# A change to a kernel

A Trainium2 kernel in Tile for eight cores. Each change is traced through the code before it is run; then its result is given, and at the end why.

## The inputs

From the reference program:

~~~python
kernel_name = 'mk_adaln_d1_jaxref_r8_d82fc0'
~~~

The reference program's inputs, by name, type and shape, before any split over the cores:

~~~text
L0_attn_x: bfloat16 [8, 1024, 128]
L0_attn_W1: bfloat16 [128, 128]
L0_attn_b1: bfloat16 [128]
L0_attn_W2: bfloat16 [128, 16]
L0_attn_b2: bfloat16 [16]
L0_attn_W3: bfloat16 [128, 16]
L0_attn_b3: bfloat16 [16]
L0_attn_Wl1: bfloat16 [128, 128]
L0_attn_bl1: bfloat16 [128]
L0_attn_Wl2: bfloat16 [128, 128]
L0_attn_bl2: bfloat16 [128]
L0_attn_Wf1: bfloat16 [256, 128]
L0_attn_bf1: bfloat16 [128]
L0_attn_Wf2: bfloat16 [128, 128]
L0_attn_bf2: bfloat16 [128]
L0_attn_state_init: bfloat16 [1, 128, 16]
L0_attn_A: bfloat16 [128, 16]
L0_ffn_W1: bfloat16 [8, 128, 512]
L0_ffn_b1: bfloat16 [8, 512]
L0_ffn_W2: bfloat16 [8, 512, 128]
L0_ffn_b2: bfloat16 [8, 128]
L0_ffn_Wr: bfloat16 [128, 8]
L0_ffn_br: bfloat16 [8]
L0_c: bfloat16 [8, 128]
L0_wmod: bfloat16 [128, 768]
~~~

## The kernel

This version passes the check below.

~~~python
from concourse import bass, mybir
BF = mybir.dt.bfloat16
F16 = mybir.dt.float16
F32 = mybir.dt.float32
I32 = mybir.dt.int32
ACT = mybir.ActivationFunctionType
ALU = mybir.AluOpType
AX = mybir.AxisListType
ET = mybir.EngineType
NJ = 4
T = NJ * 128
TH = T // 2
POOL_PAIRS = ((0, 1, 2, 3, 4, 5, 6), (0, 1, 2, 3, 4, 5, 6, 7))
OUTS = {q: (q - 3,) for q in range(3, 19)}
OUTS[9], OUTS[10] = (6, 7), ()
NB = 11
def input_shard_spec():
    m = ("core_a", "core_b", "hbm")
    return {"L0_attn_x": (m, None, None), "L0_c": (m, None)}
def run(gen):
    while True:
        try:
            next(gen)
        except StopIteration as e:
            return e.value
def weave(main, fill, ratio, skip=0):
    res = [None, None]
    alive = [True, True]
    def step(k, g):
        if alive[k]:
            try:
                next(g)
            except StopIteration as e:
                res[k], alive[k] = e.value, False
    n, acc = 0, 0.0
    while alive[0]:
        step(0, main)
        n += 1
        if n > skip:
            acc += ratio
            while acc >= 1:
                step(1, fill)
                acc -= 1
    while alive[1]:
        step(1, fill)
    return res
def kernel(tc, ins, outs):
    nc = tc.nc
    out = outs[0]
    V, S, G, PE = nc.vector, nc.scalar, nc.gpsimd, nc.tensor
    P = lambda k: ins["L0_attn_" + k]
    F = lambda k: ins["L0_ffn_" + k]
    from contextlib import ExitStack
    with ExitStack() as st:
        cp = st.enter_context(tc.sbuf_pool(name="const", bufs=1))
        wp = st.enter_context(tc.sbuf_pool(name="work", bufs=2))
        pp = st.enter_context(tc.psum_pool(name="ps", bufs=1))
        st.enter_context(tc.manual_schedule(engines={ET.PE, ET.Activation, ET.DVE, ET.Pool, ET.SP}))
        def mm_tile(dt=F32, name="mm"):
            return pp.tile([128, 512], dt, name=name, tag="mm", bufs=3)
        def load(name, ap, shape, eng, dt=BF):
            t = cp.tile(shape, dt, name="w_" + name)
            eng.dma_start(out=t[:], in_=ap)
            return t
        colh = cp.tile([128, 6], BF, name="colh")
        nc.scalar.dma_start(out=colh[:, 0:1], in_=ins["L0_c"][:, :].rearrange("o k -> k o"))
        S.preload_act_table_set("natural_log_exp_and_others")
        xt_ = cp.tile([128, 8, 128], BF, name="x_in")
        xv = P("x")[0, :, :].rearrange("(p j) d -> p j d", j=8)
        nc.sync.dma_start(out=xt_[:, 0:4, :], in_=xv[:, 0:4, :])
        wmod = load("wmod", ins["L0_wmod"][:, :], [128, 768], nc.sync)
        Wl1 = load("Wl1", P("Wl1")[:, :], [128, 128], nc.sync)
        W1a = load("W1a", P("W1")[:, :], [128, 128], nc.sync)
        Wf2 = load("Wf2", P("Wf2")[:, :], [128, 128], nc.sync)
        Wl2 = load("Wl2", P("Wl2")[:, :], [128, 128], nc.sync)
        Wf1 = load("Wf1", P("Wf1")[:, :].rearrange("(a k) h -> k a h", a=2), [128, 2, 128], nc.sync)
        nc.sync.dma_start(out=xt_[:, 4:8, :], in_=xv[:, 4:8, :])
        io_f = cp.tile([128, 128], F32, name="io_f")
        G.iota(io_f[:], [[1, 128]], base=0, channel_multiplier=-1, allow_small_or_imprecise_dtypes=True)
        for i, k in ((1, "bl1"), (2, "bl2"), (3, "bf1"), (5, "b1")):
            nc.gpsimd.dma_start(out=colh[:, i:i + 1], in_=P(k)[:].unsqueeze(1))
        A = load("A", P("A")[:, :], [128, 16], nc.gpsimd)
        nc.gpsimd.dma_start(out=colh[:, 4:5], in_=P("bf2")[:].unsqueeze(1))
        Ar = load("Ar", P("A")[:, :].rearrange("(c e) n -> c (e n)", e=8), [16, 128], nc.gpsimd)
        h0r = load("h0", P("state_init")[0, :, :].rearrange("(c e) n -> c (e n)", e=8), [16, 128], nc.gpsimd)
        W3a = load("W3a", P("W3")[:, :], [128, 16], nc.gpsimd)
        W2a = load("W2a", P("W2")[:, :], [128, 16], nc.gpsimd)
        rows = cp.tile([2, 128], BF, name="rows")
        for i, k in enumerate(("b2", "b3")):
            nc.sync.dma_start(
                out=rows[i:i + 1, :].rearrange("o (a n) -> o a n", a=8),
                in_=P(k)[:].unsqueeze(0).unsqueeze(0).to_broadcast([1, 8, 16]))
        Wr = load("Wr", F("Wr")[:, :], [128, 8], nc.sync)
        br = load("br", F("br")[:].unsqueeze(0).to_broadcast([128, 8]), [128, 8], nc.sync)
        b1p = cp.tile([128, 512], BF, name="b1p")
        b2p = cp.tile([128, 128], BF, name="b2p")
        warm = cp.tile([128, 512], F16, name="warm")
        V.memset(warm[:], 0.0)
        eps = cp.tile([128, 1], F32, name="eps")
        V.memset(eps[:], 1e-5)
        identb = cp.tile([128, 128], BF, name="identb")
        V.tensor_scalar(identb[:], io_f[:], 0.0, None, op0=ALU.is_equal)
        ident = cp.tile([128, 128], F16, name="ident")
        V.tensor_scalar(ident[:], io_f[:], 0.0, None, op0=ALU.is_equal)
        eighth = cp.tile([128, 128], F16, name="eighth")
        V.memset(eighth[:], 0.125)
        wps = pp.tile([128, 512], F32, name="wps", tag="po", bufs=1)
        def heat(n):
            for _ in range(n):
                PE.matmul(wps[:], lhsT=warm[:, 0:128], rhs=warm[:], start=True, stop=True)
        io_j = cp.tile([128, 8], F32, name="io_j")
        G.iota(io_j[:], [[-16, 8]], base=0, channel_multiplier=1, allow_small_or_imprecise_dtypes=True)
        rev8 = cp.tile([128, 8], F32, name="rev8")
        G.iota(rev8[:], [[-1, 8]], base=8, channel_multiplier=0, allow_small_or_imprecise_dtypes=True)
        rev_p = cp.tile([128, 1], F32, name="rev_p")
        G.iota(rev_p[:], [[0, 1]], base=8, channel_multiplier=-1, allow_small_or_imprecise_dtypes=True)
        ones = cp.tile([128, 128], F16, name="ones")
        upper = cp.tile([128, 128], F16, name="upper")
        Lc = cp.tile([8, 2, 8], F16, name="Lc")
        io512 = cp.tile([128, T], F16, name="io512")
        slotid = cp.tile([128, NB], F32, name="slotid")
        iob = cp.tile([8, 3], F32, name="iob")
        iob128 = cp.tile([8, 3], F32, name="iob128")
        ioe = cp.tile([8, 8], F32, name="ioe")
        pidx = cp.tile([8, 1], F32, name="pidx")
        h2s = [cp.tile([128, T + 128], F16, name=f"h2s{i}") for i in range(2)]
        W1t = cp.tile([128, 8, 512], F16, name="W1t")
        fold = cp.tile([128, 128], F16, name="fold")
        sel = cp.tile([128, 8, 128], F16, name="sel")
        last = cp.tile([128, 1], F32, name="last")
        def consts_sort():
            def iota(ap, pat, base, cm):
                G.iota(ap, pat, base=base, channel_multiplier=cm, allow_small_or_imprecise_dtypes=True)
            lf = cp.tile([8, 2, 8], F32, name="lf")
            iota(lf[:], [[1, 2], [1, 8]], 0, -1)
            iota(io512[:], [[1, T]], 0, 0)
            iota(slotid[:], [[128, NB]], -1024, 1)
            iota(iob[:], [[1, 3]], 0, 0)
            iota(iob128[:], [[128, 3]], 128, 0)
            iota(ioe[:], [[1, 8]], 0, 0)
            iota(pidx[:], [[0, 1]], 0, 1)
            G.memset(ones[:], 1.0)
            for t in h2s:
                G.memset(t[:, T:T + 128], 0.0)
            io_p = cp.tile([128, 1], F32, name="io_p")
            iota(io_p[:], [[0, 1]], 0, 1)
            G.memset(sel[:], 0.0)
            G.tensor_copy(sel[:, :, 127:128], identb[:, 0:8].unsqueeze(2))
            V.tensor_scalar(last[:], io_p[:], 127.0, None, op0=ALU.is_equal)
            V.tensor_scalar(fold[:], ident[:], last[:], cb1, op0=ALU.subtract, op1=ALU.mult)
            V.tensor_copy(fold[:, 127:128], sb)
            V.tensor_scalar(Lc[:], lf[:], 0.0, None, op0=ALU.is_gt)
            V.tensor_scalar(upper[:], io_f[:], 0.0, None, op0=ALU.is_gt)
        def ln_stats(src, tag):
            bs = wp.tile([128, NJ, 6], F32, name="bs" + tag, tag="bs")
            mv = wp.tile([128, NJ, 2], F32, name="mv" + tag, tag="mv")
            for j in range(NJ):
                V.bn_stats(bs[:, j, :], src[:, j, :])
            for j in range(NJ):
                V.bn_aggr(mv[:, j, :], bs[:, j, :])
            return mv
        def ln_rstd(mv, tag):
            r = wp.tile([128, NJ], F32, name="r" + tag, tag="ln_r")
            lv = wp.tile([128, NJ], F32, name="lv" + tag, tag="lv")
            S.activation(lv[:], mv[:, :, 1], ACT.Ln, bias=eps[:])
            S.activation(r[:], lv[:], ACT.Exp, scale=-0.5)
            return r
        def ln_rstd_v(mv, tag):
            v = wp.tile([128, NJ], F32, name="v" + tag, tag="ln_v")
            V.tensor_scalar(v[:], mv[:, :, 1], 1e-5, None, op0=ALU.add)
            yi = wp.tile([128, NJ], I32, name="yi" + tag, tag="ln_yi")
            V.tensor_scalar(yi[:], v[:].bitcast(I32), 1, None, op0=ALU.logical_shift_right)
            V.tensor_scalar(yi[:], yi[:], -1.0, float(0x5F3759DF), op0=ALU.mult, op1=ALU.add)
            y = yi[:].bitcast(F32)
            t = wp.tile([128, NJ], F32, name="t" + tag, tag="ln_t")
            u = wp.tile([128, NJ], F32, name="u" + tag, tag="ln_u")
            r = wp.tile([128, NJ], F32, name="r" + tag, tag="ln_r")
            for src, dst, a, c in ((y, u, 1.0, -3.0), (u[:], r, 1 / 16, -0.75)):
                V.scalar_tensor_tensor(t[:], src, a, v[:], op0=ALU.mult, op1=ALU.mult)
                V.tensor_tensor(t[:], t[:], src, op=ALU.mult)
                V.scalar_tensor_tensor(dst[:], t[:], c, src, op0=ALU.add, op1=ALU.mult)
            return r
        def ln_apply(src, dst, mv, r, j):
            V.tensor_scalar(dst[:, j, :], src[:, j, :], mv[:, j, 0:1], r[:, j:j + 1],
                            op0=ALU.subtract, op1=ALU.mult)
        HV = [slice(0, TH), slice(TH, T)]
        class Ps:
            def __init__(self, split, dt=F32):
                self.t = [mm_tile(dt)]
                if split:
                    self.t.append(pp.tile([128, T], dt, name="z2", tag="z", bufs=4))
                self.parts = HV if split else [slice(0, T)]
            def items(self):
                return [(k, t[:, 0:h.stop - h.start], h) for k, (t, h) in enumerate(zip(self.t, self.parts))]
        def evac(dst, ps, bias, relu):
            for k, t, h in ps.items():
                if k == 1:
                    S.activation(dst[:, h], t, ACT.Relu if relu else ACT.Identity, bias=bias)
                elif relu:
                    V.tensor_scalar(dst[:, h], t, bias, 0.0, op0=ALU.add, op1=ALU.max)
                else:
                    V.tensor_scalar(dst[:, h], t, bias, None, op0=ALU.add)
        def mm(ps, lhsT, rhs, start=True, stop=True):
            for k, t, h in ps.items():
                PE.matmul(t, lhsT=lhsT, rhs=rhs[:, h], start=start, stop=stop)
        heat(9)
        xi0 = xt_[:, 0:NJ, :]
        col = cp.tile([128, 8], F32, name="col")
        V.tensor_copy(col[:, 0:1], colh[:, 0:1])
        cc, bl1, bl2, bf1, bf2, b1r = [col[:, i:i + 1] for i in range(6)]
        ce = cp.tile([128, 1], F32, name="ce")
        V.tensor_scalar(ce[:], cc, -1.0, 80.0, op0=ALU.mult, op1=ALU.min)
        S.activation(ce[:], ce[:], ACT.Exp)
        mvA = ln_stats(xi0, "a0")
        rA = ln_rstd(mvA, "a0")
        S.preload_act_table_set("exp_and_others")
        V.tensor_scalar(ce[:], ce[:], 1.0, None, op0=ALU.add)
        V.reciprocal(ce[:], ce[:])
        silu = cp.tile([128, 128], F16, name="silu")
        V.tensor_tensor(silu[:], ce[:].to_broadcast([128, 128]), cc.to_broadcast([128, 128]), op=ALU.mult)
        mps = mm_tile(F32, "mps")
        for k, m in enumerate((0, 1, 3, 4)):
            PE.matmul(mps[:, k:k + 1], lhsT=wmod[:, m * 128:(m + 1) * 128], rhs=silu[:, 0:1], start=True, stop=True,
                      skip_group_check=True)
        gps = mm_tile(F32, "gps")
        PE.matmul(gps[:, 0:128], lhsT=silu[:], rhs=wmod[:, 256:384], start=True, stop=True, skip_group_check=True)
        PE.matmul(gps[:, 128:256], lhsT=silu[:], rhs=wmod[:, 640:768], start=True, stop=True, skip_group_check=True)
        xnA = wp.tile([128, NJ, 128], F16, name="xnA", tag="xn")
        for j in range(NJ):
            ln_apply(xi0, xnA, mvA, rA, j)
        tpA = Ps(True, F16)
        for j in range(NJ):
            PE.transpose(tpA.t[j // 2][:, (j % 2) * 128:(j % 2) * 128 + 128], xnA[:, j, :], ident[:])
        modc = cp.tile([128, 2, 2], F32, name="modc")
        V.tensor_copy(modc[:, :, 0], mps[:, 0:4:2])
        V.tensor_scalar(modc[:, :, 1], mps[:, 1:4:2], 1.0, None, op0=ALU.add)
        sa, ca1, sb, cb1 = modc[:, 0, 0:1], modc[:, 0, 1:2], modc[:, 1, 0:1], modc[:, 1, 1:2]
        wT = mm_tile(BF, "wT")
        PE.transpose(wT[:, 0:128], Wf2[:], identb[:])
        Wf2T = cp.tile([128, 128], BF, name="Wf2T")
        W21 = cp.tile([128, 128], F16, name="W21")
        gs0 = cp.tile([128, 256], F32, name="gs0")
        b1c = cp.tile([128, 1], F32, name="b1c")
        gg = cp.tile([128, 256], F32, name="gg")
        ga_bc, gb_bc = gg[:, 0:128], gg[:, 128:256]
        diag_ga = cp.tile([128, 128], F16, name="diag_ga")
        H = cp.tile([128, 2, 16, 8], F16, name="H")
        sgn = cp.tile([128, 2, 16], F32, name="sgn")
        Zn = cp.tile([128, 128, 16], BF, name="Zn")
        Znf = Zn[:].rearrange("k j n -> k (j n)")
        W2rep = cp.tile([128, 128], BF, name="W2rep")
        W3rep = cp.tile([128, 128], BF, name="W3rep")
        na = cp.tile([128, 16], BF, name="na")
        def consts_z():
            a1 = cp.tile([128, 16], BF, name="a1")
            G.tensor_scalar(a1[:], A[:], 0.0, 2.0, op0=ALU.is_lt, op1=ALU.mult)
            G.tensor_scalar(a1[:], a1[:], -1.0, None, op0=ALU.add)
            G.tensor_tensor(na[:], a1[:], A[:], op=ALU.mult)
            for q in range(4):
                sl = slice(q * 32, q * 32 + 32)
                G.tensor_tensor(Zn[:, sl, :], identb[:, sl].unsqueeze(2).to_broadcast([128, 32, 16]),
                                na[:].unsqueeze(1).to_broadcast([128, 32, 16]), op=ALU.mult)
        def consts_w():
            G.tensor_copy(W3rep[:].rearrange("k (a n) -> k a n", a=8), W3a[:].unsqueeze(1).to_broadcast([128, 8, 16]))
            G.tensor_copy(W2rep[:].rearrange("k (a n) -> k a n", a=8), W2a[:].unsqueeze(1).to_broadcast([128, 8, 16]))
        rowc = cp.tile([128, 34], F32, name="rowc")
        b2c, b3c = rowc[:, 32:33], rowc[:, 33:34]
        def consts_p():
            cps = mm_tile(BF, "cps")
            PE.transpose(cps[:, 0:16], Ar[:], identb[0:16, 0:16])
            PE.transpose(cps[:, 16:32], h0r[:], identb[0:16, 0:16])
            PE.transpose(cps[:, 32:34], rows[:], identb[0:2, 0:2])
            S.activation(rowc[:], cps[:, 0:34], ACT.Copy)
        def consts_v():
            gsg = cp.tile([128, 256], F32, name="gsg")
            V.tensor_scalar(gsg[:], gs0[:], 0.0, 2.0, op0=ALU.is_ge, op1=ALU.mult)
            gab = cp.tile([128, 256], F32, name="gab")
            V.scalar_tensor_tensor(gab[:], gsg[:], -1.0, gs0[:], op0=ALU.add, op1=ALU.mult)
            V.tensor_scalar(gab[:], gab[:], 0.25, None, op0=ALU.max)
            V.scalar_tensor_tensor(gg[:], gsg[:], -1.0, gab[:], op0=ALU.add, op1=ALU.mult)
        def consts_g():
            G.tensor_scalar(sgn[:, 0, :], rowc[:, 0:16], 0.0, None, op0=ALU.is_ge)
            G.tensor_scalar(sgn[:, 1, :], rowc[:, 0:16], 0.0, None, op0=ALU.is_lt)
            mj0 = cp.tile([128, 8], F32, name="mj0")
            G.tensor_scalar(mj0[:], io_j[:], 0.0, None, op0=ALU.is_ge)
            maskj = cp.tile([128, 8], F32, name="maskj")
            G.tensor_scalar(maskj[:], io_j[:], 15.0, None, op0=ALU.is_le)
            G.tensor_tensor(maskj[:], maskj[:], mj0[:], op=ALU.mult)
            G.tensor_tensor(diag_ga[:], ident[:], ga_bc, op=ALU.mult)
            Hm = cp.tile([128, 16, 8], F32, name="Hm")
            G.tensor_tensor(Hm[:], rowc[:, 16:32].unsqueeze(2).to_broadcast([128, 16, 8]),
                            maskj[:].unsqueeze(1).to_broadcast([128, 16, 8]), op=ALU.mult)
            G.tensor_tensor(Hm[:], Hm[:], ga_bc.rearrange("p (c j) -> p c j", c=16), op=ALU.mult)
            G.tensor_tensor(H[:], Hm[:].unsqueeze(1).to_broadcast([128, 2, 16, 8]),
                            sgn[:].unsqueeze(3).to_broadcast([128, 2, 16, 8]), op=ALU.mult)
        def modulate(dst, tp, scale, bias):
            for k, t, h in tp.items():
                if k == 1:
                    S.activation(dst[:, h], t, ACT.Identity, bias=bias, scale=scale)
                else:
                    V.tensor_scalar(dst[:, h], t, scale, bias, op0=ALU.mult, op1=ALU.add)
        def front(i, box, tp, split, table, hooks=(), side=None):
            hT = wp.tile([128, T], F16, name="hT")
            modulate(hT, tp, ca1, sa)
            if split:
                V.tensor_copy(col[:, 1:6], colh[:, 1:6])
                S.activation(Wf2T[:], wT[:, 0:128], ACT.Copy)
                S.activation(gs0[:], gps[:, 0:256], ACT.Copy)
            yield
            ps = Ps(split)
            mm(ps, Wl1[:], hT)
            psf = Ps(split)
            mm(psf, Wf1[:, 0, :], hT, True, False)
            l1 = wp.tile([128, T], F16, name="l1")
            evac(l1, ps, bl1, True)
            yield
            ps = Ps(split)
            mm(ps, Wl2[:], l1)
            l2 = wp.tile([128, T], F16, name="l2")
            if table:
                for k, t, h in ps.items():
                    S.activation(l2[:, h], t, ACT.Tanh, bias=bl2)
                S.preload_act_table_set("natural_log_exp_and_others")
            else:
                yt = wp.tile([128, T], F32, name="yt")
                V.tensor_scalar(yt[:], ps.t[0][:], bl2, 40.0, op0=ALU.add, op1=ALU.min)
                yield
                next(side)
                yield
                S.activation(yt[:], yt[:], ACT.Exp, scale=2.0)
                S.activation(yt[:], yt[:], ACT.Ln, bias=1.0)
                yield
                S.activation(yt[:], yt[:], ACT.Exp, scale=-1.0)
                V.tensor_scalar(l2[:], yt[:], -2.0, 1.0, op0=ALU.mult, op1=ALU.add)
            for hook in hooks:
                hook()
            if split:
                w21 = mm_tile(F32, "w21")
                PE.matmul(w21[:, 0:128], lhsT=Wf2T[:], rhs=W1a[:], start=True, stop=True)
                b21 = mm_tile(F32, "b21")
                PE.matmul(b21[:, 0:1], lhsT=W1a[:], rhs=colh[:, 4:5], start=True, stop=True)
                V.tensor_copy(W21[:], w21[:, 0:128])
                V.tensor_tensor(b1c[:], b21[:, 0:1], b1r, op=ALU.add)
            yield
            mm(psf, Wf1[:, 1, :], l2, False, True)
            f1 = wp.tile([128, T], F16, name="f1")
            evac(f1, psf, bf1, True)
            yield
            ps = Ps(split)
            mm(ps, W21[:], f1)
            yc = wp.tile([128, T], F32, name="yc")
            ex = wp.tile([128, T], F32, name="ex")
            de = wp.tile([128, T], F16, name="de")
            for k, t, h in ps.items():
                V.tensor_scalar(yc[:, h], t, b1c[:], 30.0, op0=ALU.add, op1=ALU.min)
            if not split:
                yield
                next(side)
                yield
            for k, t, h in ps.items():
                S.activation(ex[:, h], yc[:, h], ACT.Exp)
            for k, t, h in ps.items():
                S.activation(yc[:, h], ex[:, h], ACT.Ln, bias=1.0)
            psx = mm_tile(F32, "psx")
            PE.matmul(psx[:], lhsT=Wf2[:], rhs=f1[:], start=True, stop=True)
            if not split:
                yield
            for k, t, h in ps.items():
                V.scalar_tensor_tensor(de[:, h], t, b1c[:], yc[:, h], op0=ALU.add, op1=ALU.max)
            xt = wp.tile([128, T], F16, name="xt")
            if split:
                S.activation(xt[:], psx[:], ACT.Identity, bias=bf2)
            else:
                V.tensor_scalar(xt[:], psx[:], bf2, None, op0=ALU.add)
            box["f"][i] = (de, xt)
            yield
        def front_c(i, box):
            de, xt = box["f"][i]
            psc = mm_tile(F32, "psc")
            PE.matmul(psc[:], lhsT=W3rep[:], rhs=xt[:], start=True, stop=True)
            Cr = box["C"][i] = wp.tile([128, T], F16, name="Cr")
            V.tensor_scalar(Cr[:], psc[:], b3c, None, op0=ALU.add)
        def front_q(i, box):
            de, xt = box["f"][i]
            psb = mm_tile(F32, "psb")
            PE.matmul(psb[:], lhsT=W2rep[:], rhs=xt[:], start=True, stop=True)
            CB = wp.tile([128, T], F16, name="CB")
            V.scalar_tensor_tensor(CB[:], psb[:], b2c, box["C"][i][:], op0=ALU.add, op1=ALU.mult)
            q = wp.tile([128, T], F16, name="q")
            V.tensor_tensor(q[:], xt[:], de[:], op=ALU.mult)
            yield
            pcb = mm_tile(F32, "pcb")
            PE.matmul(pcb[:], lhsT=eighth[:], rhs=CB[:], start=True, stop=True)
            qc = box["q"][i] = wp.tile([128, T], F16, name="qc")
            V.tensor_tensor(qc[:], pcb[:], q[:], op=ALU.mult)
            yield
        def attention(box):
            po, Es, gcs = {}, {}, {}
            def outs_(q):
                i, p = divmod(q, 8)
                if p == 0:
                    po[i] = pp.tile([128, NJ, 128], F32, name="po", tag="po", bufs=1)
                for k in range(2):
                    for s in range(2):
                        c = p * 2 + s
                        for j in range(NJ):
                            PE.matmul(po[i][:, j, c * 8:(c + 1) * 8], lhsT=gcs[q][k][:, s, j * 128:(j + 1) * 128],
                                      rhs=H[:, k, c, :], start=(c == 0 and j == 0 and k == 0), stop=False,
                                      skip_group_check=True)
                if p == 7:
                    for j in range(NJ):
                        PE.matmul(po[i][:, j, :], lhsT=box["q"][i][:, j * 128:(j + 1) * 128], rhs=diag_ga[:],
                                  start=False, stop=True, skip_group_check=True)
                    box["po"][i] = po[i]
            zs = {}
            def z_(q):
                i, p = divmod(q, 8)
                for s in range(2):
                    c = p * 2 + s
                    z = pp.tile([128, T], F32, name="z", tag="z", bufs=4)
                    PE.matmul(z[:], lhsT=Znf[:, c * 128:(c + 1) * 128], rhs=box["f"][i][0][:], start=True, stop=True)
                    zs[c + 16 * i] = z
            def weigh(q, k, src):
                i, p = divmod(q, 8)
                gc = wp.tile([128, 2, T], F16, name=f"gc{k}", bufs=5)
                eng = G if k == 0 and p in POOL_PAIRS[i] else V
                eng.tensor_tensor(gc[:], src[:], box["C"][i][:].unsqueeze(1).to_broadcast([128, 2, T]), op=ALU.mult)
                gcs.setdefault(q, {})[k] = gc
            z_(0)
            for q in range(16 + 3):
                if q == 15:
                    box["z"] = True
                if q + 1 < 16:
                    while box["f"][(q + 1) // 8] is None:
                        yield
                    z_(q + 1)
                if q < 16:
                    E = Es[q] = wp.tile([128, 2, T], F16, name="E", bufs=6)
                    for s in range(2):
                        S.activation(E[:, s, :], zs.pop(q * 2 + s)[:], ACT.Exp)
                yield
                if 1 <= q <= 16:
                    g = wp.tile([128, 2, T], F16, name="g", bufs=4)
                    S.activation(g[:], Es[q - 1][:], ACT.Exp, scale=-1.0, bias=1.0)
                    weigh(q - 1, 0, Es[q - 1])
                    weigh(q - 1, 1, g)
                for k in OUTS.get(q, ()):
                    outs_(k)
                yield
        def route(i, po):
            x2 = wp.tile([128, NJ, 128], F32, name="x2")
            V.tensor_tensor(x2[:], po[:], xt_[:, i * NJ:(i + 1) * NJ, :], op=ALU.add)
            mv = ln_stats(x2, "b")
            yield
            if i == 0:
                yield
                yield
                r = ln_rstd(mv, "b")
                yield
            else:
                r = ln_rstd_v(mv, "b")
            xn = wp.tile([128, NJ, 128], F16, name="xn2")
            for j in range(NJ):
                ln_apply(x2, xn, mv, r, j)
            yield
            tp = Ps(False, F16)
            for j in range(NJ):
                PE.transpose(tp.t[0][:, j * 128:(j + 1) * 128], xn[:, j, :], ident[:])
            G.memset(xn[:, :, 127:128], 1.0)
            h2T = wp.tile([128, T], F16, name="h2T")
            modulate(h2T, tp, cb1, sb)
            yield
            lp = mm_tile(F32, "lp")
            for j in range(NJ):
                PE.matmul(lp[:, j * 8:(j + 1) * 8], lhsT=h2T[:, j * 128:(j + 1) * 128], rhs=Wr[:], start=True, stop=True,
                          skip_group_check=True)
            yield
            lg = wp.tile([128, NJ, 8], F32, name="lg")
            V.tensor_tensor(lg[:], lp[:, 0:NJ * 8].rearrange("p (j e) -> p j e", j=NJ),
                            br[:].unsqueeze(1).to_broadcast([128, NJ, 8]), op=ALU.add)
            mx = wp.tile([128, NJ], F32, name="mx")
            V.tensor_reduce(mx[:], lg[:], axis=AX.X, op=ALU.max)
            V.tensor_tensor(lg[:], lg[:], mx[:].unsqueeze(2).to_broadcast([128, NJ, 8]), op=ALU.subtract)
            w8 = wp.tile([128, NJ, 8], F32, name="w8")
            r8 = rev8[:].unsqueeze(1).to_broadcast([128, NJ, 8])
            V.scalar_tensor_tensor(w8[:], lg[:], 0.0, r8, op0=ALU.is_ge, op1=ALU.mult)
            lab = wp.tile([128, NJ], F32, name="lab")
            V.tensor_reduce(lab[:], w8[:], axis=AX.X, op=ALU.max)
            labx = lab[:].unsqueeze(2).to_broadcast([128, NJ, 8])
            oh = wp.tile([128, NJ, 8], F16, name="oh")
            V.tensor_tensor(oh[:], w8[:], labx, op=ALU.is_equal)
            ol = wp.tile([128, NJ, 8], F16, name="ol")
            V.tensor_tensor(ol[:], labx, r8, op=ALU.is_gt)
            yield
            if i == 0:
                yield
            cn = mm_tile(F32, "cn")
            pl = cn[:, 0:64].rearrange("p (a j e) -> p a j e", a=2, j=NJ)
            def count(o, w, x):
                PE.matmul(o, lhsT=w, rhs=x, start=False, stop=False, skip_group_check=True)
            for a in range(2):
                PE.matmul(pl[:, a], lhsT=upper[:], rhs=oh[:], start=(a == 0), stop=False, skip_group_check=True)
            for k in range(1, NJ):
                for a in range(2):
                    count(pl[:, a, k:NJ, :], ones[:], oh[:, 0:NJ - k, :])
            for k in range(NJ):
                count(pl[:, 0], ones[:], ol[:, k, :].unsqueeze(1).to_broadcast([128, NJ, 8]))
            for k in range(NJ):
                count(cn[0:8, 64:65], oh[:, k, :], ones[:, 0:1])
            yield
            pr = wp.tile([128, 2, NJ, 8], F32, name="pr")
            V.tensor_tensor(pr[:], pl, oh[:].unsqueeze(1).to_broadcast([128, 2, NJ, 8]), op=ALU.mult)
            pos = wp.tile([128, 2, NJ], F32, name="pos")
            V.tensor_reduce(pos[:], pr[:], axis=AX.X, op=ALU.add)
            base = wp.tile([1, 8], I32, name="base")
            V.tensor_copy(base[:], cn[0:1, 0:8])
            perm = wp.tile([128, NJ, T], F16, name="perm")
            for j in range(NJ):
                V.tensor_scalar(perm[:, j, :], io512[:], pos[:, 0, j:j + 1], None, op0=ALU.is_equal)
            t3 = wp.tile([8, 3], F32, name="t3")
            V.tensor_tensor(t3[:], cn[0:8, 64:65].to_broadcast([8, 3]), iob128[:], op=ALU.is_gt)
            t1 = wp.tile([8, 1], F32, name="t1")
            V.tensor_reduce(t1[:], t3[:], axis=AX.X, op=ALU.add)
            t1h = wp.tile([8, 1], F16, name="t1h")
            V.tensor_copy(t1h[:], t1[:])
            yield
            if i == 0:
                yield
                yield
            xs = mm_tile(F32, "xs")
            for j in range(NJ):
                PE.matmul(xs[:], lhsT=xn[:, j, :], rhs=perm[:, j, :], start=(j == 0), stop=(j == NJ - 1))
            if i == 0:
                yield
                yield
                V.tensor_copy(h2s[i][:, 0:T], xs[:])
            else:
                V.tensor_copy(h2s[i][:, 0:TH], xs[:, 0:TH])
                S.activation(h2s[i][:, TH:T], xs[:, TH:T], ACT.Copy)
            PE.matmul(cn[:, 72:88], lhsT=t1h[:].to_broadcast([8, 128]), rhs=Lc[:], start=False, stop=True,
                      skip_group_check=True)
            ov = wp.tile([128, 2, 8], F32, name="ov")
            V.tensor_copy(ov[:], cn[:, 72:88].rearrange("p (a e) -> p a e", a=2))
            yield
            return dict(i=i, x2=x2, lg=lg, base=base, oh=oh, ov=ov, lab=lab, pos=pos)
        def places(rt):
            oh, ov, lab, pos = rt["oh"], rt["ov"], rt["lab"], rt["pos"]
            def total(x):
                for h in (4, 2, 1):
                    G.tensor_tensor(x[:, :, 0:h], x[:, :, 0:h], x[:, :, h:2 * h], op=ALU.add)
                return x[:, :, 0]
            c3 = wp.tile([8, 3, 8], F32, name="c3")
            for b in range(3):
                G.tensor_scalar(c3[:, b, :], ov[0:8, 1, :], float(b), None, op0=ALU.is_le)
            eb = total(c3)
            ebi = rt["ebi"] = wp.tile([1, 3], I32, name="ebi")
            G.tensor_scalar(ebi[:], eb[0:1, :], 7.0, None, op0=ALU.min)
            o3 = wp.tile([1, 3, 8], F32, name="o3")
            for b in range(3):
                G.tensor_scalar(o3[:, b, :], ioe[0:1, :], eb[0:1, b:b + 1], None, op0=ALU.is_equal)
            g8 = wp.tile([1, 8], F32, name="g8")
            G.tensor_scalar(g8[:], ov[0:1, 0, :], -128.0, None, op0=ALU.mult)
            bf = wp.tile([1, 8], F32, name="bf")
            G.tensor_copy(bf[:], rt["base"][:])
            G.tensor_tensor(g8[:], g8[:], bf[:], op=ALU.add)
            G.tensor_tensor(o3[:], o3[:], g8[:].unsqueeze(1).to_broadcast([1, 3, 8]), op=ALU.mult)
            sti = rt["sti"] = wp.tile([1, 3], I32, name="sti")
            stf = wp.tile([1, 3], F32, name="stf")
            G.tensor_tensor(stf[:], total(o3), iob128[0:1, :], op=ALU.add)
            G.tensor_scalar(sti[:], stf[:], float(T), None, op0=ALU.min)
            ohb = rt["ohb"] = wp.tile([128, 3], F16, name="ohb")
            G.memset(ohb[:], 0.0)
            G.tensor_scalar(ohb[0:8, :], eb, pidx[:], None, op0=ALU.is_equal)
            po_ = wp.tile([128, NJ, 8], F32, name="po_")
            G.tensor_tensor(po_[:], oh[:], ov[:, 0, :].unsqueeze(1).to_broadcast([128, NJ, 8]), op=ALU.mult)
            ovx = wp.tile([128, NJ], F32, name="ovx")
            G.tensor_tensor(ovx[:], total(po_), lab[:], op=ALU.add)
            G.tensor_scalar(ovx[:], ovx[:], -1.0, None, op0=ALU.add)
            isov = wp.tile([128, NJ], F32, name="isov")
            G.tensor_scalar(isov[:], pos[:, 1, :], 128.0, None, op0=ALU.is_ge)
            G.tensor_tensor(ovx[:], ovx[:], isov[:], op=ALU.mult)
            G.tensor_tensor(ovx[:], ovx[:], lab[:], op=ALU.subtract)
            G.tensor_scalar(ovx[:], ovx[:], 128.0, None, op0=ALU.mult)
            slot = wp.tile([128, NJ], F16, name="slot")
            G.tensor_tensor(slot[:], ovx[:], pos[:, 1, :], op=ALU.add)
            yield
            bp = mm_tile(F32, "bp")
            for j in range(NJ):
                PE.matmul(bp[:, j * 128:(j + 1) * 128], lhsT=slot[:, j:j + 1].to_broadcast([128, 128]), rhs=ident[:],
                          start=True, stop=True, skip_group_check=True)
            prow = wp.tile([128, T], F16, name="prow")
            S.activation(prow[:], bp[:], ACT.Copy)
            yield
            permT = rt["permT"] = wp.tile([128, NB, T], F16, name="permT")
            for b in range(NB):
                V.tensor_scalar(permT[:, b, :], prow[:], slotid[:, b:b + 1], None, op0=ALU.is_equal)
                if b % 2 == 1:
                    yield
            yield
        def gate_of(lg, by_tanh):
            u = wp.tile([128, NJ, 8], F32, name="u")
            if by_tanh:
                S.activation(u[:], lg[:], ACT.Tanh, scale=0.5)
                d = wp.tile([128, NJ, 8], F32, name="ud")
                V.tensor_scalar(d[:], u[:], -1.0, 1.0, op0=ALU.mult, op1=ALU.add)
                V.reciprocal(d[:], d[:])
                V.scalar_tensor_tensor(u[:], u[:], 1.0, d[:], op0=ALU.add, op1=ALU.mult)
            else:
                S.activation(u[:], lg[:], ACT.Exp)
            gate = wp.tile([128, NJ], F32, name="gate")
            V.tensor_reduce(gate[:], u[:], axis=AX.X, op=ALU.add)
            V.reciprocal(gate[:], gate[:])
            return gate
        def fold_weights():
            for e in range(8):
                wp_ = mm_tile(F32, "wf")
                PE.matmul(wp_[:], lhsT=fold[:], rhs=W1s[:, e, :], start=True, stop=False)
                PE.matmul(wp_[:], lhsT=sel[:, e, :], rhs=b1p[:], start=False, stop=True)
                V.tensor_copy(W1t[:, e, :], wp_[:])
                yield
        def get(t, hi, why):
            return list(nc.values_load_multi_w_load_instructions(t, engines=(ET.PE,), min_val=0, max_val=hi,
                                                                 skip_runtime_bounds_check_because=why)[1])
        def hot(rt, b):
            o = identb[:, b:b + 1] if b < 8 else rt["ohb"][:, b - 8:b - 7]
            return o.to_broadcast([128, 128])
        def weights(W, rt, b, cols):
            if b < 8:
                return W[:, b, cols]
            return W[:, bass.ds(rt["expert3"][b - 8], 1), cols].rearrange("k o f -> k (o f)")
        def l1_block(rt, b, ps):
            if b == 0:
                rt["first"] = get(rt["base"][:], T, "a count of the piece's tokens")
            if b == 8:
                rt["first"] += get(rt["sti"][:], T, "a place in the piece, or 128 to 384 for an empty block")
                rt["expert3"] = get(rt["ebi"][:], 7, "clamped to 7, a sum of comparisons")
            x = h2s[rt["i"]][:, bass.ds(rt["first"][b], 128)]
            for f in range(4):
                o = ps[:, f * 128:(f + 1) * 128]
                PE.matmul(o, lhsT=weights(W1t, rt, b, slice(f, 512, 4)), rhs=x, start=True, stop=True, skip_group_check=True)
        def gelu_block(rt, b, ps):
            hid = wp.tile([128, 512], F16, name="hid", bufs=6)
            S.activation(hid[:], ps[:], ACT.Gelu)
            rt.setdefault("hid", {})[b] = hid
        def l2_block(rt, b):
            if b % 4 == 0:
                rt["y"] = mm_tile(F32, "y")
            o = rt["y"][:, (b % 4) * 128:(b % 4) * 128 + 128]
            for f in range(4):
                PE.matmul(o, lhsT=rt["hid"][b][:, f * 128:(f + 1) * 128],
                          rhs=weights(W2s, rt, b, slice(f * 128, (f + 1) * 128)), start=(f == 0), stop=False,
                          skip_group_check=True)
            PE.matmul(o, lhsT=hot(rt, b), rhs=b2p[:], start=False, stop=True, skip_group_check=True)
            if b % 4 == 3 or b == NB - 1:
                n = (b % 4 + 1) * 128
                ys = wp.tile([128, 512], F16, name="ys", bufs=4)
                if rt["i"] == 0:
                    S.activation(ys[:, 0:n], rt["y"][:, 0:n], ACT.Copy)
                else:
                    V.tensor_copy(ys[:, 0:n], rt["y"][:, 0:n])
                rt.setdefault("ys", []).append(ys)
        def blocks(rt, pre):
            for b in range(NB + 2):
                if b < NB:
                    if b >= len(pre):
                        ps = pp.tile([128, T], F32, name="z", tag="z", bufs=4)
                        l1_block(rt, b, ps)
                        gelu_block(rt, b, ps)
                if b >= 2:
                    l2_block(rt, b - 2)
                yield
        def unsort(rt, gate, ob, eng, tag):
            gg_ = wp.tile([128, NJ, 128], F32, name="gg_")
            G.tensor_tensor(gg_[:], gb_bc.unsqueeze(1).to_broadcast([128, NJ, 128]),
                            gate[:].unsqueeze(2).to_broadcast([128, NJ, 128]), op=ALU.mult)
            if tag == "po":
                rps = [pp.tile([128, 2, 128], F32, name="rp", tag="po", bufs=1)]
            else:
                rps = [mm_tile(F32, "rp")[:, 0:256].rearrange("p (j d) -> p j d", j=2)]
            rps.append(pp.tile([128, T], F32, name="rp2", tag="z", bufs=4)[:, 0:256].rearrange("p (j d) -> p j d", j=2))
            for g in range(3):
                while len(rt.get("ys", ())) <= g:
                    yield
                for j in range(NJ):
                    for b in range(4 * g, min(4 * g + 4, NB)):
                        PE.matmul(rps[j // 2][:, j % 2, :], lhsT=rt["permT"][:, b, j * 128:(j + 1) * 128],
                                  rhs=rt["ys"][g][:, (b % 4) * 128:(b % 4) * 128 + 128], start=(b == 0 and j % 2 == 0),
                                  stop=(b == NB - 1), skip_group_check=True)
                    if g == 2 and j % 2:
                        o1 = wp.tile([128, 2, 128], F32, name="o1")
                        V.tensor_tensor(o1[:], rps[j // 2][:], gg_[:, j - 1:j + 1, :], op=ALU.mult)
                        eng.tensor_tensor(ob[j // 2], o1[:], rt["x2"][:, j - 1:j + 1, :], op=ALU.add)
                        rt["done"] = True
                    yield
        PARTS = ((0, NJ), (NJ, 2), (NJ + 2, 2))
        every = [cp.tile([128, 8, n * 128], BF, name=f"every{j0}") for j0, n in PARTS]
        def send(k, ob):
            inc = cc_.remote_dma_broadcast_einops(every[k][:], ob[:].rearrange("p j d -> p (j d)"), remote_sem=cc_.sems[k],
                                                  repeat="R p f -> S p R f")
            cc_.wait_inc(cc_.sems[k], inc, acquire=[every[k][:]])
        def store(k):
            j0, n = PARTS[k]
            for h in range(2):
                rs = slice(4 * h, 4 * h + 4)
                (nc.sync, nc.scalar if k == 2 else nc.sync)[h].dma_start(
                    out=out[rs, :, :].rearrange("r (p j) d -> p r (j d)", j=8)[:, :, j0 * 128:(j0 + n) * 128],
                    in_=every[k][:, rs, :])
        consts_z()
        consts_w()
        G.memset(b1p[:], 0.0)
        G.memset(b2p[:], 0.0)
        W1s = load("W1s", F("W1")[:, :, :].rearrange("e k f -> k e f"), [128, 8, 512], nc.sync)
        W2s = load("W2s", F("W2")[:, :, :].rearrange("e (k c) d -> k e (c d)", c=4), [128, 8, 512], nc.sync)
        nc.sync.dma_start(out=b1p[0:8, :], in_=F("b1")[:, :])
        nc.sync.dma_start(out=b2p[0:8, :], in_=F("b2")[:, :])
        box = {"z": False, "f": [None, None], "C": [None, None], "q": [None, None], "po": [None, None]}
        xiB = xt_[:, NJ:2 * NJ, :]
        xnB = wp.tile([128, NJ, 128], F16, name="xnB", tag="xn")
        mvB = []
        fa = front(0, box, tpA, True, True, (lambda: mvB.append(ln_stats(xiB, "a1")),))
        for k in range(4):
            next(fa)
            heat(1)
            if k == 2:
                consts_p()
        run(fa)
        rB = ln_rstd(mvB[0], "a1")
        def ln_b():
            for j in range(NJ):
                ln_apply(xiB, xnB, mvB[0], rB, j)
        ln_b()
        consts_v()
        consts_sort()
        consts_g()
        def fill():
            tp = Ps(False, F16)
            for j in range(NJ):
                PE.transpose(tp.t[0][:, j * 128:(j + 1) * 128], xnB[:, j, :], ident[:])
            front_c(0, box)
            yield
            yield from front(1, box, tp, False, False, (), front_q(0, box))
            front_c(1, box)
            yield
            yield from front_q(1, box)
            yield from fold_weights()
            while box["po"][0] is None:
                yield
            rt = yield from route(0, box["po"][0])
            box["gate"] = gate_of(rt["lg"], False)
            while box["po"][1] is None:
                yield
            pre = []
            for b in range(3):
                pre.append(mm_tile(F32, "l1p"))
                l1_block(rt, b, pre[b])
            return rt, pre
        _, (rtA, preA) = weave(attention(box), fill(), 1)
        cc_ = st.enter_context(tc.collective(replica_groups=[list(range(8))], shared_outs=[e[:] for e in every], sems=3))
        S.preload_act_table_set("gelu_and_others")
        S_r = route(1, box["po"][1])
        next(S_r)
        next(S_r)
        for b in range(3):
            gelu_block(rtA, b, preA[b])
        obA = wp.tile([128, NJ, 128], BF, name="ob")
        fA = blocks(rtA, preA)
        pA = places(rtA)
        for what in "pffffffffrfrrffrfpfrrpppppp":
            next({"f": fA, "r": S_r, "p": pA}[what], None)
        run(fA)
        run(pA)
        rtB = run(S_r)
        uA = unsort(rtA, box["gate"], [obA[:, 0:2, :], obA[:, 2:4, :]], G, "po")
        pB = places(rtB)
        gateB = gate_of(rtB["lg"], True)
        obB = [wp.tile([128, n, 128], BF, name=f"obB{k}") for k, (_, n) in enumerate(PARTS[1:])]
        g2 = unsort(rtB, gateB, [obB[0][:], obB[1][:]], V, "mm")
        fB = blocks(rtB, ())
        for k in range(NB + 2):
            next(fB)
            for _ in range((1, 0, 0, 0, 0, 1, 2, 2, 2)[k] if k < 9 else 0):
                next(pB, None)
            if k < 6:
                next(uA, None)
                next(uA, None)
            if k == 6:
                run(uA)
                send(0, obA)
            if k >= 8:
                next(g2)
                next(g2)
        store(0)
        while "done" not in rtB:
            next(g2)
        send(1, obB[0])
        store(1)
        run(g2)
        send(2, obB[1])
        store(2)
~~~

## The check

Each version is built for the chip and then run in the instruction-level simulator with its race detector on. The run must end, and the outputs must be finite and agree with the reference within bounds. A version can fail by a data race, a semaphore race, a deadlock, NaN or inf, wrong values, a read of memory that it has not written, or a refusal by the build. The simulator fills memory that was never written with NaN and refuses most reads of bytes that still belong to an earlier tile. Tile gives a tile its slot at its first write; tiles of one tag take their slots in the order in which the code first writes them, while other ready work may be reordered; a deadlock over slots is found when the kernel is built. The race detector takes semaphore waits and drains, with what follows from them, as order. Queue order serves between TensorE's matmuls and transposes, except in the row-tile case below; on another engine it does not order a compute instruction's write after an earlier compute instruction's read, whatever the distance. It also counts as data races, when nothing orders them, two engines on one PSUM bank and 32-partition quadrant, reads included; two matmuls from different row tiles of one tiling mode into one bank and quadrant; and two Pool instructions in which different Q7 cores both read or both write the same 16 partitions, the cores being counted from each operand's start partition. A wait on an engine's compute instruction covers its earlier compute instructions. Most reads of SBUF or PSUM bytes last written under another tensor's name are refused, padding included.

## Change 1, to the kernel above

~~~diff
--- before.py
+++ after.py
@@ -426,6 +426,7 @@
                 eng = G if k == 0 and p in POOL_PAIRS[i] else V
                 eng.tensor_tensor(gc[:], src[:], box["C"][i][:].unsqueeze(1).to_broadcast([128, 2, T]), op=ALU.mult)
                 gcs.setdefault(q, {})[k] = gc
+            fold = fold_weights()
             z_(0)
             for q in range(16 + 3):
                 if q == 15:
@@ -446,6 +447,8 @@
                     weigh(q - 1, 1, g)
                 for k in OUTS.get(q, ()):
                     outs_(k)
+                if q >= 1:
+                    next(fold, None)
                 yield
         def route(i, po):
             x2 = wp.tile([128, NJ, 128], F32, name="x2")
@@ -527,7 +530,7 @@
             if i == 0:
                 yield
                 yield
-            xs = mm_tile(F32, "xs")
+            xs = pp.tile([128, T], F32, name="xs", tag="z", bufs=4) if i else mm_tile(F32, "xs")
             for j in range(NJ):
                 PE.matmul(xs[:], lhsT=xn[:, j, :], rhs=perm[:, j, :], start=(j == 0), stop=(j == NJ - 1))
             if i == 0:
@@ -571,20 +574,31 @@
             ohb = rt["ohb"] = wp.tile([128, 3], F16, name="ohb")
             G.memset(ohb[:], 0.0)
             G.tensor_scalar(ohb[0:8, :], eb, pidx[:], None, op0=ALU.is_equal)
+            yield
             po_ = wp.tile([128, NJ, 8], F32, name="po_")
-            G.tensor_tensor(po_[:], oh[:], ov[:, 0, :].unsqueeze(1).to_broadcast([128, NJ, 8]), op=ALU.mult)
             ovx = wp.tile([128, NJ], F32, name="ovx")
-            G.tensor_tensor(ovx[:], total(po_), lab[:], op=ALU.add)
-            G.tensor_scalar(ovx[:], ovx[:], -1.0, None, op0=ALU.add)
             isov = wp.tile([128, NJ], F32, name="isov")
-            G.tensor_scalar(isov[:], pos[:, 1, :], 128.0, None, op0=ALU.is_ge)
-            G.tensor_tensor(ovx[:], ovx[:], isov[:], op=ALU.mult)
-            G.tensor_tensor(ovx[:], ovx[:], lab[:], op=ALU.subtract)
-            G.tensor_scalar(ovx[:], ovx[:], 128.0, None, op0=ALU.mult)
             slot = wp.tile([128, NJ], F16, name="slot")
-            G.tensor_tensor(slot[:], ovx[:], pos[:, 1, :], op=ALU.add)
-            yield
-            bp = mm_tile(F32, "bp")
+            ovb = ov[:, 0, :].unsqueeze(1).to_broadcast([128, NJ, 8])
+            if rt["i"] == 0:
+                G.tensor_tensor(po_[:], oh[:], ovb, op=ALU.mult)
+                G.tensor_tensor(ovx[:], total(po_), lab[:], op=ALU.add)
+                G.tensor_scalar(ovx[:], ovx[:], -1.0, None, op0=ALU.add)
+                G.tensor_scalar(isov[:], pos[:, 1, :], 128.0, None, op0=ALU.is_ge)
+                G.tensor_tensor(ovx[:], ovx[:], isov[:], op=ALU.mult)
+                G.tensor_tensor(ovx[:], ovx[:], lab[:], op=ALU.subtract)
+                G.tensor_scalar(ovx[:], ovx[:], 128.0, None, op0=ALU.mult)
+                G.tensor_tensor(slot[:], ovx[:], pos[:, 1, :], op=ALU.add)
+            else:
+                V.tensor_tensor(po_[:], oh[:], ovb, op=ALU.mult)
+                V.tensor_reduce(ovx[:], po_[:], axis=AX.X, op=ALU.add)
+                V.tensor_tensor(ovx[:], ovx[:], lab[:], op=ALU.add)
+                V.tensor_scalar(isov[:], pos[:, 1, :], 128.0, None, op0=ALU.is_ge)
+                V.scalar_tensor_tensor(ovx[:], ovx[:], -1.0, isov[:], op0=ALU.add, op1=ALU.mult)
+                V.tensor_tensor(ovx[:], ovx[:], lab[:], op=ALU.subtract)
+                V.scalar_tensor_tensor(slot[:], ovx[:], 128.0, pos[:, 1, :], op0=ALU.mult, op1=ALU.add)
+            yield
+            bp = pp.tile([128, T], F32, name="bp", tag="z", bufs=4)
             for j in range(NJ):
                 PE.matmul(bp[:, j * 128:(j + 1) * 128], lhsT=slot[:, j:j + 1].to_broadcast([128, 128]), rhs=ident[:],
                           start=True, stop=True, skip_group_check=True)
@@ -669,10 +683,12 @@
                 if b >= 2:
                     l2_block(rt, b - 2)
                 yield
-        def unsort(rt, gate, ob, eng, tag):
-            gg_ = wp.tile([128, NJ, 128], F32, name="gg_")
-            G.tensor_tensor(gg_[:], gb_bc.unsqueeze(1).to_broadcast([128, NJ, 128]),
+        def gains(gate):
+            t = wp.tile([128, NJ, 128], F32, name="gg_")
+            G.tensor_tensor(t[:], gb_bc.unsqueeze(1).to_broadcast([128, NJ, 128]),
                             gate[:].unsqueeze(2).to_broadcast([128, NJ, 128]), op=ALU.mult)
+            return t
+        def unsort(rt, gg_, ob, eng, tag):
             if tag == "po":
                 rps = [pp.tile([128, 2, 128], F32, name="rp", tag="po", bufs=1)]
             else:
@@ -742,7 +758,6 @@
             front_c(1, box)
             yield
             yield from front_q(1, box)
-            yield from fold_weights()
             while box["po"][0] is None:
                 yield
             rt = yield from route(0, box["po"][0])
@@ -764,21 +779,24 @@
             gelu_block(rtA, b, preA[b])
         obA = wp.tile([128, NJ, 128], BF, name="ob")
         fA = blocks(rtA, preA)
+        ggA = gains(box["gate"])
         pA = places(rtA)
-        for what in "pffffffffrfrrffrfpfrrpppppp":
+        for what in "pffffffffrfrrffrpfpfrrpppppp":
             next({"f": fA, "r": S_r, "p": pA}[what], None)
         run(fA)
         run(pA)
         rtB = run(S_r)
-        uA = unsort(rtA, box["gate"], [obA[:, 0:2, :], obA[:, 2:4, :]], G, "po")
+        uA = unsort(rtA, ggA, [obA[:, 0:2, :], obA[:, 2:4, :]], G, "po")
         pB = places(rtB)
-        gateB = gate_of(rtB["lg"], True)
+        next(pB)
+        next(pB)
+        ggB = gains(gate_of(rtB["lg"], True))
         obB = [wp.tile([128, n, 128], BF, name=f"obB{k}") for k, (_, n) in enumerate(PARTS[1:])]
-        g2 = unsort(rtB, gateB, [obB[0][:], obB[1][:]], V, "mm")
+        g2 = unsort(rtB, ggB, [obB[0][:], obB[1][:]], V, "mm")
         fB = blocks(rtB, ())
         for k in range(NB + 2):
             next(fB)
-            for _ in range((1, 0, 0, 0, 0, 1, 2, 2, 2)[k] if k < 9 else 0):
+            for _ in range((0, 0, 1, 1, 1, 1, 1, 2)[k] if k < 8 else 0):
                 next(pB, None)
             if k < 6:
                 next(uA, None)
@@ -786,7 +804,7 @@
             if k == 6:
                 run(uA)
                 send(0, obA)
-            if k >= 8:
+            if k >= 7:
                 next(g2)
                 next(g2)
         store(0)
~~~

### Trace

**1. The hunks, in order.**
- `attention`: creates `fold = fold_weights()` and calls `next(fold, None)` at the end of each trip with `q >= 1`. This touches tag `mm` (3 banks), `W1t`, PE and V.
- `route`: `xs` takes tag `z` (4 banks) when `i` is 1, else `mm`.
- `places`: a new `yield` after `ohb`. The slot arithmetic stays on G for piece 0 and moves to V for piece 1. `bp` moves from `mm` to `z`.
- `unsort`: its first product becomes `gains`, which returns the `gg_` tile.
- `fill`: loses `yield from fold_weights()`.
- Tail: `ggA` is made earlier, the schedule string has one more `p`, `pB` is advanced twice before `gate_of`, the `pB` counts change, and `g2` starts at `k >= 7`.

**2. Does the local name `fold` break `fold_weights`?** The generator reads `lhsT=fold[:]` from the scope of `kernel`, where `fold = cp.tile([128, 128], F16, name="fold")`. The assignment in `attention` makes a local of that function only, and `attention` uses it nowhere as a tile. The name is harmless.

**3. Are the fold operands written before q = 1?** `fold`, `sel` and `last` come from `consts_sort()`, called before `weave`. `W1s` and `b1p` are loaded before `front(0)`, with `G.memset(b1p[:], 0.0)` ahead of the partial DMA. All precede the first `next(fold, None)` in code, so the tracked dependencies cover them.

**4. Is `W1t` complete before its first read?** The generator yields once per expert: q=1 writes e=0, q=4 writes e=3, q=8 writes e=7, and q=9 exhausts it into `None`. The first reader is `l1_block` at the end of `fill`, behind `while box["po"][1] is None`. That is set by `outs_(15)`, and `OUTS[18]` is `(15,)`. All eight experts precede it.

**5. Can the interleaved `wf` tiles jam tag `mm`?** The allocator matters here. In `front(0)`, `psf`, `l2`'s `ps`, `w21` and `b21` are written in that order while `psf` is still open, so strict rotation over three slots would put `b21` on `psf`'s slot. That code passes, so slots come from whatever is free, and live counts decide.

Each `wf` is written by PE and copied by V inside one `next`, so it is live in no yield. It needs at most two other `mm` tiles live at any yield of `fill`:
- After `front_c(0)`: `tp`, one.
- After `l1`, and through the `yt` yields: `psf`, one; the Wl2 `ps` has been read into `yt`.
- `side`'s `psb` and `pcb` are each consumed before their yield.
- After `mm(ps, W21[:], f1)`: `ps`, one, held because `de` rereads it.
- After `psx`: `ps` and `psx`, two. With `wf` that is three.
- `route(0)`: `lp`, then `cn`, then `cn` with `xs`, two at most.

The fit is exact, never over. Every release a `wf` waits for stands earlier in code, so no cycle arises. `pre` takes three banks only after the fold is finished.

**6. Does `fill` moving earlier break attention?** Without fold, `fill` uses about 15 steps before it waits on `box["po"][0]`, set at q=9 by `OUTS[9]` = (6, 7). `route(0)` then reads `po[0]` into `x2` directly after, before `outs_(8)` at q=11 opens the second `po`. The single `po` bank is released in code order.

**7. Does `xs` in tag `z` collide?** For `i` = 1 the write happens after `weave`, when every attention `z` has been read by its `Exp`. The evacuation by V and S follows with no yield between, so the tile is transient. V and S do read one bank, which the PSUM page of the Trainium skill calls a collision if simultaneous. Both reads belong to one tile, and Tile serializes same-bank pairs of two engines within a tensor. The suspicion ends there.

**8. Is the V arithmetic of piece 1 equal to the G form?** G gives ((total + lab − 1)·isov − lab)·128 + pos. V gives the reduced sum plus lab, then `(ovx + -1.0) * isov`, minus lab, then `ovx * 128.0 + pos`. They are identical. With total 2, lab 5, isov 1, pos 130, each yields 258. Operands are SBUF tiles from partition 0, so the two-input quadrant hazard in the VectorE page does not apply. The reduce writes F32; `slot` is F16 as before, with the same integers.

**9. Schedule string for piece A.** `places` now yields nine times: after `ohb`, after `slot`, after `prow`, five in `permT`, one at the end. The string has nine `p`. The first sets `ebi`, `sti` and `ohb`, before the ninth `f`, which is b=8 and reads `rt["sti"]` and `rt["ebi"]`. There are 13 `f`, equal to NB + 2. There are six `r`, which with the two earlier `next(S_r)` make eight, matching the yields of `route(1)`.

Banks of `mm`: `y` for blocks 4–7 is live beside `tp`, then `lp`; later `y` for 8–10 beside `cn`. The maximum is two. `bp` in `z` is read at once by `prow`.

**10. Piece B.** Two `next(pB)` reach the yield after `slot`. Then k=2 makes `prow`, k=3 writes `permT` b=0,1, k=4 writes 2,3, k=5 writes 4,5, k=6 writes 6,7, and k=7 writes 8,9 and then 10. Within trip 7 the `pB` calls stand before `next(g2)`, so is `permT` there for its first reader? It is entirely written, and `rt["permT"]` exists.

At k=7 `g2` needs `ys[0]`, appended at k=5. At k=9 it needs `ys[1]`, appended by `l2_block(7)` in that trip's `next(fB)`. At k=11 it yields idle. At k=12 `ys[2]` exists and j=0,1 set `done`. `send(1, obB[0])` follows with `obB[0]` written.

`z` peaks at `rp2` of A, a block tile and `bp`, three of four. A's `rp2` has its last read at the second `next(uA, None)` of k=5, before `run(uA)` in k=6. `mm` holds `rp` and `y`.

**11. Work tiles.** `gg_`, `gate`, `permT`, `ebi`, `sti` and `ohb` each have two slots, for A and B. `ggA` reads `box["gate"]` and `gb_bc`, both produced earlier. The new G order adds no instruction with a shifted start partition, so Q7 cores keep their own 16 partitions.

**12. Weighing.** No step ended in a fault. The riskiest new access is the `wf` matmul beside a live `ps` and `psx`, which takes the last `mm` bank. It closes on `V.tensor_copy(W1t[:, e, :], wp_[:])` standing before the `yield`. The forecast is that the version will pass.

Verdict before the run: it passes the check (chance of passing: 90 in 100).

### Result

The version passed the check.

## Why change 1 passed

A near version read memory that it had not written, or went out of bounds:

~~~text
concourse.bass_interp.WorkerFailure: Worker process crashed during simulation: 1 (exit code 1), 2 (exit code 1), 3 (exit code 1), 4 (exit code 1), 5 (exit code 1), 6 (exit code 1), 7 (exit code 1), 8 (exit code 1)
Worker 1 raised RuntimeError: Attempt to read data for sbuf tensor permT_1545 (id: 277) accessed memory that's uninitialized
(The other workers' errors are in this exception's `raised`, and on stderr.)
~~~

From that version to this one:

~~~diff
--- before.py
+++ after.py
@@ -797,5 +797,5 @@
         for k in range(NB + 2):
             next(fB)
-            for _ in range((0, 0, 1, 1, 1, 1, 1, 1)[k] if k < 8 else 0):
+            for _ in range((0, 0, 1, 1, 1, 1, 1, 2)[k] if k < 8 else 0):
                 next(pB, None)
             if k < 6:
~~~

The place most likely to break was the number of resumptions given to `pB`. Python runs a generator's lines only when `next` is called, so a store behind a missing `next` is never emitted; the code decides this. The added `yield` after `ohb` gives `places` nine yields: `ohb`, slot, `prow`, five in the `permT` loop, and the last. Block b=10 is written only by the ninth resumption.

Here `next(pB)` twice plus 0+0+1+1+1+1+1+2 = 7 makes nine. Trip k=7 writes b=8,9 and then b=10. `g2` first reads b=10 in group 2, at k=12, once `ys[2]` exists.

The near version differs only in the last count, 1 instead of 2, so it makes eight resumptions and stops after b=9. Its message, an uninitialized read of `permT_1545`, can only come from the matmul with `lhsT=rt["permT"][:, b, j * 128:(j + 1) * 128]` at b=10: no other line reads `permT`, and `run(pA)` finishes piece A's. The earlier kernel had eight yields and counts 1+1+2+2+2 = 8, so there too the last block was written.

The hoisted fold also holds: `V.tensor_copy(W1t[:, e, :], wp_[:])` empties each `wf` before its yield.

On a chip. No chip run of this version is shown, and a pass in the simulator leaves that open.

The trace in hindsight. Step 10 decided it: it walked `permT` to "8,9 and then 10" at k=7, which is exactly the store the near version lacks. Step 12 ranked the `wf` bank as the riskiest access; that risk was real and step 5 closed it, while the near run shows that the generator count was also a thin margin. Recounts agree: nine `p`, 13 `f`, six `r`, 15 steps of `fill`, eight yields of `route(1)`. Step 5 inferred slot choice from the earlier kernel's passing; the pass agrees with this.

To carry over. When a change adds a `yield` to a generator resumed by a fixed count table, recount the resumptions up to the last store that a later read needs, including any `next` calls made outside the loop.
